# A change to a kernel

A Trainium2 kernel in raw Bass. Each change is traced through the code before it is run; then its result is given, and at the end why.

## The inputs

From the reference program:

~~~python
kernel_name = 'mk_cond_resid_d4_seqx_r4_44df15'
~~~

The reference program's inputs, by name, type and shape:

~~~text
x: float32 [8, 512, 256]
cond_1024: float32 [8, 256]
L0_cond_Wx: float32 [256, 256]
L0_cond_Wh: float32 [256, 256]
L0_cond_b: float32 [256]
L1_cond_Wx: float32 [256, 1024]
L1_cond_Wh: float32 [256, 1024]
L1_cond_b: float32 [1024]
L2_cond_w_q: float32 [256, 256]
L2_cond_b_q: float32 [256]
L2_cond_w_k: float32 [256, 256]
L2_cond_b_k: float32 [256]
L2_cond_w_v: float32 [256, 256]
L2_cond_b_v: float32 [256]
L2_cond_w_o: float32 [256, 256]
L2_cond_b_o: float32 [256]
L2_cond_w_f1: float32 [256, 1024]
L2_cond_b_f1: float32 [1024]
L2_cond_w_f2: float32 [1024, 256]
L2_cond_b_f2: float32 [256]
L2_cond_w_ada: float32 [256, 1536]
L2_cond_b_ada: float32 [1536]
L3_cond_gate_w: float32 [768, 4]
L3_cond_gate_b: float32 [4]
L3_cond_time_w: float32 [256, 8]
L3_cond_time_b: float32 [8]
L3_cond_ew1: float32 [4, 256, 1024]
L3_cond_eb1: float32 [4, 1024]
L3_cond_ew2: float32 [4, 1024, 256]
L3_cond_eb2: float32 [4, 256]
L3_cond_sw1: float32 [256, 1024]
L3_cond_sb1: float32 [1024]
L3_cond_sw2: float32 [1024, 256]
L3_cond_sb2: float32 [256]
~~~

## The kernel

This version passes the check below. Parts that the changes do not touch are left out, as marked.

~~~python
import math
from contextlib import ExitStack
import numpy as np
import concourse.bass as bass
from concourse import mybir
fp32 = mybir.dt.float32
fp16 = mybir.dt.float16
bf16 = mybir.dt.bfloat16
u32 = mybir.dt.uint32
ALU = mybir.AluOpType
ACT = mybir.ActivationFunctionType
AX = mybir.AxisListType
P = 128
NB, T, D = 8, 512, 256
KC = D // P
CH = 16
NCH = T // CH
H, HD = 16, 16
FF = 1024
FC = FF // P
E, TOPK = 4, 2
NQ = T // P
EPS = 1e-7
MAXT = float(np.float32(1.0 - 1e-5))
ATMAX = math.atanh(MAXT)
beta = lambda a, b: math.exp(math.lgamma(a) + math.lgamma(b) - math.lgamma(a + b))
TO_HEADS = beta(HD / 2, 0.5) / beta(D / 2, 0.5)
FROM_HEADS = 1.0 / TO_HEADS
SEG = T // 3
SEGS = [(0, SEG), (SEG, 2 * SEG), (2 * SEG, T)]
HALF_WAY = FC + 3
STEPS = (1 + TOPK) * FC
GROUP_ENDS = (FC - 1, HALF_WAY - 1, 2 * FC - 1, STEPS - 1)
class Signal:
    def __init__(self, nc, ctx, name, per=1):
        self.sem, self.per = ctx.enter_context(nc.semaphore(name)), per
    def at(self, round_, n=None):
        return self.sem, round_ * self.per + (self.per if n is None else n)
class Chain:
    def __init__(self, nc, ctx, name):
        self.sem, self.n = ctx.enter_context(nc.semaphore(name)), 0
    def link(self, ins):
        ins.then_inc(self.sem, 1)
# ... lines 44 to 257 stand in the diff
    with nc.Block() as block:
        @block.gpsimd
        def _(pool):
            for name in R.TOTAL:
                pool.wait_ge(sem[name], R.TOTAL[name])
                pool.sem_inc(sem[name], -R.TOTAL[name])
class Weights:
    def __init__(self, nc, ctx, A):
        sb = lambda n, s, d=fp32: ctx.enter_context(nc.sbuf_tensor(n, s, d))
        self.loads, self.loaded = [], ctx.enter_context(nc.semaphore("weights_loaded"))
        self.of = {}
        for name, shape in (("wqkv", [P, KC, 3 * D]), ("wo", [P, KC, D]), ("wf1", [P, KC, FF]), ("wf2", [P, FC, D]),
                            ("sw1", [P, KC, FF]), ("sw2", [P, FC, D]), ("gate_w", [P, 3 * KC, E]),
                            ("bf1", [P, FC]), ("sb1", [P, FC]), ("segs", [P, 3, NQ]), ("I", [P, P])):
            self.of[name] = sb("W_" + name, shape)
            self.loads.append((self.of[name][tuple([slice(None)] * len(shape))], A[name]))
        for name, width in (("bqkv", 3 * D), ("bo", D), ("bf2", D), ("sb2", D)):
            self.of[name] = sb("W_" + name, [P, width])
            self.loads.append((self.of[name][:, :], A[name].partition_broadcast(P)))
        self.gateb = sb("gateb", [1, E])
        self.loads.append((self.gateb[:, :], A["gate_b"]))
        self.modrow = sb("modrow", [1, NB, 2 * E])
class Conditioning:
    def __init__(self, nc, mem, A, W):
        sb = lambda n, s: mem.enter_context(nc.sbuf_tensor(n, s, fp32))
        self.wada, self.cond, self.timew = sb("wada", [P, KC, 6 * D]), sb("cond2", [P, KC, NB]), sb("timew", [P, KC, 2 * E])
        self.bada, self.silu, self.timeb = sb("bada", [NB, 6 * D]), sb("silu", [P, KC, NB]), sb("timeb", [1, 2 * E])
        for dst, src in ((self.wada[:, :, :], A["w_ada"]), (self.cond[:, :, :], A["condT"]), (self.timew[:, :, :], A["time_w"]),
                         (self.bada[:, :], A["b_ada"].partition_broadcast(NB)), (self.timeb[:, :], A["time_b"])):
            W.loads.append((dst, src))
def conditioning(nc, ctx, C, W, ada_dram, ada_out):
    with ExitStack() as mem:
        ps = [mem.enter_context(nc.psum_tensor(f"psA{i}", [P, 512], fp32)) for i in range(4)]
        ada = C.bada
        ada_ps, ada_done, sigmoid, silu_done, mod_ps = (Signal(nc, ctx, n) for n in ("ada_ps", "ada_done", "sigmoid", "silu_done", "mod_ps"))
        own = Chain(nc, ctx, "own_cond")
        with nc.Block() as block:
            @block.tensor
            def _(pe):
                for j in range(3):
                    for k in range(KC):
                        last = pe.matmul(ps[j][0:NB, :], C.cond[:, k, :], C.wada[:, k, j * 512:(j + 1) * 512], start=k == 0, stop=k == KC - 1)
                    last.then_inc(ada_ps.sem, 1)
                pe.wait_ge(silu_done.sem, 1)
                for b in range(NB):
                    for k in range(KC):
                        last = pe.matmul(ps[3][0:1, b * 2 * E:(b + 1) * 2 * E], C.silu[:, k, b:b + 1], C.timew[:, k, :], start=k == 0, stop=k == KC - 1)
                last.then_inc(mod_ps.sem, 1)
            @block.scalar
            def _(act):
                act.activation(C.silu[:, :, :], C.cond[:, :, :], ACT.Sigmoid).then_inc(sigmoid.sem, 1)
            @block.vector
            def _(dve):
                for j in range(3):
                    dve.wait_ge(ada_ps.sem, j + 1)
                    own.link(dve.tensor_tensor(ada[:, j * 512:(j + 1) * 512], ps[j][0:NB, :], C.bada[:, j * 512:(j + 1) * 512], ALU.add))
                dve.wait_ge(own.sem, own.n)
                for j in (1, 4):
                    dve.tensor_scalar(ada[:, j * D:(j + 1) * D], ada[:, j * D:(j + 1) * D], 1.0, None, ALU.add).then_inc(ada_done.sem, 1)
# ... lines 317 to 319 left out
                own.link(dve.tensor_tensor(W.modrow[:, :, :], ps[3][0:1, 0:NB * 2 * E].rearrange("p (b e) -> p b e", b=NB),
                                           C.timeb[:, :].unsqueeze(1).to_broadcast([1, NB, 2 * E]), ALU.add))
# ... lines 322 to 325 left out
            def _(sp):
                sp.wait_ge(ada_done.sem, 2)
                sp.dma_start(ada_dram, ada[:, :]).then_inc(ada_out.sem, 16)
                sp.wait_ge(ada_out.sem, 16)
class Stage:
    SIGNALS = {
# ... lines 332 to 337 left out
        "x_hi": 1, "ss": 7, "ratio": 2, "z": 2, "zT_hi": 1, "qkv": NQ, "qk": 2 * NQ, "lo": 2 * NQ, "splT_dve": 5, "oT": 4, "O": 4,
# ... lines 339 to 342 left out
    def __init__(self, nc, ctx, mem, W):
        sb = lambda n, s, d=fp32: mem.enter_context(nc.sbuf_tensor(n, s, d))
        self.nc, self.W, self.modrow, self.gateb = nc, W.of, W.modrow, W.gateb
        self.PS = [mem.enter_context(nc.psum_tensor(f"bank{i}", [P, 2, 512], fp32)) for i in range(4)]
        self.ada = sb("adab", [P, 6, D])
        self.ew1, self.ew2 = [sb(f"ew1_{i}", [P, KC, FF]) for i in range(TOPK)], [sb(f"ew2_{i}", [P, FC, D]) for i in range(TOPK)]
        self.x3, self.x3T = sb("x3", [P, NQ, D]), sb("x3T", [P, KC, T])
        self.exp_scratch = sb("exp_scratch", [P, 1])
        self.hidden, self.weighted = sb("hidden", [P, 3, T]), sb("weighted", [P, NQ, D])
        self.eb2, self.eb1 = [sb(f"eb2_{i}", [P, D]) for i in range(TOPK)], sb("eb1s", [P, TOPK, FC])
        self.xT = sb("xT", [P, KC, T])
        self.x, self.x1, self.z, self.w = sb("x", [P, NQ, D]), sb("x1", [P, NQ, D]), sb("z", [P, NQ, D]), sb("w_", [P, NQ, D])
        self.zT = sb("zT", [P, KC, T])
        self.big = sb("big", [P, 2 * 2048])
        self.qkv = self.big[:, 0:NQ * 3 * D].rearrange("p (q a h d) -> p q a h d", q=NQ, a=3, h=H)
        self.spl, self.splT = sb("spl", [P, 2, NQ, H, 4, HD], fp16), sb("splT", [P, 2, H // 2, T], fp16)
# ... lines 359 to 361 left out
        self.oT = self.spl[:, 0].rearrange("p q h s d -> p (q h s d)").bitcast(fp32).rearrange("p (g t) -> p g t", g=H // 4)
        self.O = self.spl[:, 1].rearrange("p q h s d -> p (q h s d)").bitcast(fp32).rearrange("p (q h d) -> p q h d", q=NQ, h=H)
        self.xin = self.big[:, 0:KC * T].rearrange("p (k t) -> p k t", k=KC)
        self.pflat = self.pexp[:, :, :, :].rearrange("p a b c -> p (a b c)")
        self.st6, self.mv, self.acc, self.S = sb("st6", [P, NQ, 6]), sb("mv", [P, NQ, 2]), sb("acc", [P, 8, NQ]), sb("S", [P, 24, NQ])
# ... lines 367 to 370 left out
        self.ones, self.half, self.mhalf = sb("ones_", [P, P]), sb("half", [P, NQ * 3]), sb("mhalf", [P, NQ])
# ... lines 372 to 380 left out
    def y_bank(self, q):
        return self.bank(6 + q // 2)[:, (q % 2) * D:(q % 2 + 1) * D]
def stage_constants(nc, ctx, M):
    halves, own = Signal(nc, ctx, "vt_zero"), Signal(nc, ctx, "vt_one")
    with nc.Block() as block:
        @block.gpsimd
        def _(pool):
            pool.memset(M.ones[:, :], 1.0)
            pool.memset(M.half[:, :], 0.5)
# ... lines 390 to 395 left out
        def _(dve):
            dve.tensor_copy(M.I16[:, :], M.W["I"][:, :])
def tensor_batch(pe, M, b, front, experts):
    e, bank, W, I = b - 1, M.bank, M.W, M.W["I"]
    at = lambda name, round_, n=None: M.sig[name].at(round_, n)
    def up(i):
        if not experts:
            return
        n, m = divmod(i, FC)
# ... lines 405 to 413 left out
    def down(i):
        if not experts:
            return
        n, m = divmod(i, FC)
# ... lines 418 to 425 left out
        for q in range(NQ):
            last = pe.matmul(M.y_bank(q), M.hidden[:, i % 3, q * P:(q + 1) * P], M.expert(n)[1][:, m, :],
                             start=opens and q % 2 == 0, stop=closes, skip_group_check=True)
# ... lines 429 to 434 left out
    def transposes(src, banks, done):
        for k in range(KC):
            for q in range(NQ):
                last = pe.transpose(bank(banks[k])[:, q * P:(q + 1) * P], src[:, q, k * P:(k + 1) * P], I[:, :])
            last.then_inc(M.sem(done), 1)
# ... lines 440 to 446 left out
    if front:
        pe.wait_ge(*at("x2_in", b))
        for q in range(NQ):
            for k in range(KC):
                columns = bank(q // 2)[:, (q % 2) * D:(q % 2 + 1) * D].rearrange("p (j k u) -> p j k u", k=KC, u=32)[:, :, k, :]
                last = pe.transpose(columns, M.xin[:, k, q * P:(q + 1) * P], I[:, :])
# ... lines 453 to 459 left out
    if front:
# ... lines 461 to 466 left out
        for q in range(NQ):
            b0, b1 = (0, 1) if q % 2 == 0 else (2, 3)
            if q >= 2:
                pe.wait_ge(*at("qkv", b, q - 1))
            for (lo, hi), bk in (((0, 512), b0), ((512, 768), b1)):
# ... lines 472 to 475 left out
    if front:
        for a in (0, 1):
            if a:
                down(HALF_WAY - 2)
            for hp2 in range(H // 4):
                v16 = bank(hp2).bitcast(fp16)
                for q in range(NQ):
# ... lines 483 to 488 left out
                    for j in range(2):
                        hp = 2 * hp2 + j
                        src = M.spl[:, a, q, 2 * hp:2 * hp + 2].rearrange("p h s d -> p (h s d)")
                        last = pe.transpose(v16[:, j * 512 + q * P:j * 512 + (q + 1) * P], src, M.I16[:, :])
                last.then_inc(M.sem("splT_ps"), 1)
        down(HALF_WAY - 1)
        units = [(g, kc) for g in range(H // 4) for kc in range(NQ)]
        def scores(n):
            g, kc = units[n]
            for pr in range(2):
                if n:
                    pe.wait_ge(*at("exps", b, 2 * (n - 1) + pr + 1))
                elif pr == 0:
                    pe.wait_ge(*at("splT_act", b))
                    pe.wait_ge(*at("splT_dve", b))
                for j in range(2):
                    hp, rows = 2 * g + pr, slice(64 * j, 64 * j + 64)
                    last = pe.matmul(bank(2 * pr + j), M.splT[rows, 1, hp, kc * P:(kc + 1) * P], M.splT[rows, 0, hp, :], start=True, stop=True)
                last.then_inc(M.sem("scores"), 1)
        def values(n):
            g, kc = units[n]
# ... lines 510 to 514 left out
            if kc == 0 and g >= 2:
                pe.wait_ge(*at("oT", b, g - 1))
            for j in range(4):
                last = pe.matmul(bank(4 + g % 2)[32 * j:32 * j + 32, :], M.vt[:, kc, 4 * g + j, :], M.pexp[:, n % 2, j, :],
                                 start=kc == 0, stop=kc == NQ - 1, tile_position=(0, 32 * j))
            last.then_inc(M.sem("av"), 1)
        def back(g):
            if g == 0 and experts:
                pe.wait_ge(*at("y_dve", e))
            pe.wait_ge(*at("oT", b, g + 1))
            if g >= 2:
                pe.wait_ge(*at("O", b, g - 1))
            for q in range(NQ):
                last = pe.transpose(bank(6 + g % 2)[:, q * P:(q + 1) * P], M.oT[:, g, q * P:(q + 1) * P], I[:, :])
            last.then_inc(M.sem("O_ps"), 1)
        scores(0)
        for n, (g, kc) in enumerate(units):
            if n + 1 < len(units):
# ... lines 533 to 541 left out
    if front:
# ... lines 543 to 547 left out
        for q in range(NQ):
            for k in range(KC):
                last = pe.matmul(bank(2 + q // 2)[:, (q % 2) * D:(q % 2 + 1) * D], M.zT[:, k, q * P:(q + 1) * P], W["wo"][:, k, :], start=k == 0, stop=k == KC - 1)
# ... lines 551 to 556 left out
    if front:
        pe.wait_ge(*at("zsT_lo", b))
        pe.wait_ge(*at("zsT_hi", b))
        def second(m):
            pe.wait_ge(*at("u", b, m + 1))
            for q in range(NQ):
                last = pe.matmul(bank(2 + q // 2)[:, (q % 2) * D:(q % 2 + 1) * D], M.uT[:, m, q * P:(q + 1) * P], W["wf2"][:, m, :],
                                 start=(m == 0 and q % 2 == 0), stop=m == FC - 1, skip_group_check=True)
# ... lines 565 to 575 left out
        for q in range(NQ):
            last = pe.matmul(bank(0)[:, q:q + 1], M.xT[:, 0, q * P:(q + 1) * P], M.ones[:, 0:1], start=q == 0, stop=True, skip_group_check=True)
# ... lines 578 to 581 left out
    if front:
        pe.wait_ge(*at("x_out", b))
        transposes(M.x1, (0, 1), "x3T_ps")
def vector_batch(dve, M, b, front, experts):
    e, bank, S, acc, hs, W, z = b - 1, M.bank, M.S, M.acc, M.hs, M.W, M.z
# ... lines 587 to 590 left out
    G = lambda i, m=8: M.gr[:, 8 * i:8 * i + m]
# ... lines 592 to 597 left out
    def gate_input():
        up(dve.tensor_tensor(M.x3[:, :, :], M.x1[:, :, :], W["sb2"][:, :].unsqueeze(1).to_broadcast([P, NQ, D]), ALU.add), "x3_moved")
# ... lines 600 to 607 left out
        Gc.link(dve.tensor_scalar(M.gi[:, 0, :], M.gi[:, 0, :], 1.0 / T, None, ALU.mult))
        up(dve.tensor_scalar(M.gi[:, 1:3, :], M.gi[:, 1:3, :], 1.0 / (T - SEG), None, ALU.mult), "gate_in")
    def gate_logits():
        dve.wait_ge(*at("logits", e))
        Gc.link(dve.tensor_tensor(G(0, E), bank(2)[0:1, 0:E], M.gateb[:, :], ALU.add))
        dve.wait_ge(Gc.sem, Gc.n)
        Gc.link(dve.tensor_tensor(G(0, E), G(0, E), M.modrow[:, e, 0:E], ALU.mult))
        dve.wait_ge(Gc.sem, Gc.n)
        Gc.link(dve.tensor_tensor(G(0, E), G(0, E), M.modrow[:, e, E:2 * E], ALU.add))
        dve.wait_ge(Gc.sem, Gc.n)
        Gc.link(dve.memset(G(2), -1.0))
        up(dve.tensor_reduce(G(1, 1), G(0, E), AX.X, ALU.max, negate=True), "l_max")
    def gate_softmax():
        dve.wait_ge(*at("l_exp", e))
        Gc.link(dve.tensor_reduce(G(3, 1), G(2, E), AX.X, ALU.add))
# ... lines 623 to 799 left out
    if front:
# ... lines 801 to 804 left out
        for q in range(NQ):
            b0, b1 = (0, 1) if q % 2 == 0 else (2, 3)
            flat = M.qkv[:, q].rearrange("p a h d -> p (a h d)")
            dve.wait_ge(*at("qkv_ps", b, q + 1))
            C.link(dve.scalar_tensor_tensor(flat[:, 0:512], bank(b0)[:, 0:512], S[:, 1, q:q + 1], W["bqkv"][:, 0:512], ALU.mult, ALU.add))
            up(dve.scalar_tensor_tensor(flat[:, 512:768], bank(b1)[:, 0:256], S[:, 1, q:q + 1], W["bqkv"][:, 512:768], ALU.mult, ALU.add), "qkv")
# ... lines 811 to 839 left out
        for q in range(NQ):
# ... lines 841 to 843 left out
            for a in (0, 1):
                dst = M.spl[:, a, q].rearrange("p h (s t) d -> p h s t d", t=2)
                hi = [dst[:, :, 0, :, :], dst[:, :, :, 0, :]][a]
                lo = [dst[:, :, 1, :, :], dst[:, :, :, 1, :]][a]
# ... lines 848 to 857 left out
    if front:
# ... lines 859 to 861 left out
        for g in range(H // 4):
            dve.wait_ge(*at("av", b, NQ * (g + 1)))
            up(dve.tensor_copy(M.oT[:, g, :], bank(4 + g % 2)), "oT")
# ... lines 865 to 867 left out
        sqv = M.big[:, 0:NQ * D].rearrange("p (q h d) -> p q h d", q=NQ, h=H)
# ... lines 869 to 898 left out
        mobius_sum(M.x1, 0)
        dve.wait_ge(C.sem, C.n)
        statistics(M.x1, range(NQ))
        moments()
        log_norm(at("pow", b, 7), at("log", b, 2))
        normalise(M.x1, at("pow", b, 8))
# ... lines 905 to 912 left out
        for m in range(1, FC):
# ... lines 914 to 916 left out
            up(dve.tensor_tensor(M.xT[:, 0, :], M.big[:, 0:T] if m == 1 else M.xT[:, 0, :], M.big[:, m * T:(m + 1) * T], ALU.add), "u_ss")
# ... lines 918 to 924 left out
        mobius_products((2, 3), W["bf2"], 5, M.x1, 1)
        mobius_factors(at("pow", b, 11), 1)
        mobius_sum(M.x1, 1)
        dve.wait_ge(C.sem, C.n)
        up(dve.tensor_tensor(M.x1[:, :, :], M.x1[:, :, :], M.x[:, :, :], ALU.add), "x_out")
        dve.wait_ge(*at("x3T_ps", b, 2))
        up(dve.tensor_copy(M.x3T[:, 1, :], bank(1)), "x3T_hi")
def scalar_batch(act, M, b, front, experts):
    e, bank, S, acc, hs, W, z, big = b - 1, M.bank, M.S, M.acc, M.hs, M.W, M.z, M.big
# ... lines 934 to 936 left out
    def hidden(*chunks):
        if not experts:
            return
        for i in chunks:
            n, m = divmod(i, FC)
# ... lines 942 to 946 left out
            up(act.activation(M.hidden[:, i % 3, :], bank(4 + i % 2), ACT.Gelu_apprx_tanh, bias=M.expert(n)[2][:, m:m + 1]), "hidden")
    def outputs(group):
        if not experts:
            return
        n = GROUP_ENDS[group] // FC
        act.wait_ge(*at("edown", e, GROUP_ENDS[group] + 1))
        if group:
            act.wait_ge(*at("y", e, NQ * group))
# ... lines 955 to 958 left out
    def squares(src, row, where, q, raises=None):
        ins = act.activation(big[:, (where + q) * D:(where + q + 1) * D], src[:, q, :], ACT.Square, accum_out=acc[:, row, q:q + 1])
# ... lines 961 to 966 left out
    if experts:
        act.wait_ge(*at("l_max", e))
        up(act.activation(M.gr[:, 16:16 + E], M.gr[:, 0:E], ACT.Exp, bias=M.gr[:, 8:9]), "l_exp")
# ... lines 970 to 974 left out
    if front:
# ... lines 976 to 989 left out
        for q in range(NQ):
            for a in (0, 1):
                dst = M.spl[:, a, q].rearrange("p h (s t) d -> p h s t d", t=2)
                hi = [dst[:, :, 0, :, :], dst[:, :, :, 0, :]][a]
# ... lines 994 to 1012 left out
        up(act.activation(big[:, 0:NQ * D].rearrange("p (q h d) -> p q h d", q=NQ, h=H), M.O[:, :, :, 0:HD], ACT.Square), "o_sq")
# ... lines 1014 to 1020 left out
    if front:
# ... lines 1022 to 1034 left out
        up(act.activation(S[:, 12, :], S[:, 11, :], ACT.Tanh), "tanh")
# ... lines 1036 to 1051 left out
        for m in range(FC):
            act.wait_ge(*at("u_ps", b, m + 1))
            up(act.activation(M.uT[:, m, :], bank(m % 2), ACT.Identity, bias=W["bf1"][:, m:m + 1]), "u")
            act.wait_ge(*at("u", b, m + 1))
            up(act.activation(big[:, m * T:(m + 1) * T], M.uT[:, m, :], ACT.Square), "u_sq")
# ... lines 1057 to 1066 left out
        up(act.activation(S[:, 12, :], S[:, 11, :], ACT.Tanh), "tanh")
        act.wait_ge(*at("pq", b, 2))
        for q in range(NQ):
            up(act.activation(z[:, q, :], M.x1[:, q, :], ACT.Identity, scale=S[:, 17, q:q + 1]), "xp")
# ... lines 1071 to 1077 left out
def gpsimd_batch(pool, M, b, front, experts):
    e, S, acc = b - 1, M.S, M.acc
# ... lines 1080 to 1084 left out
    def add_outputs(group):
        if experts:
            for q in range(NQ):
                if group == 0 and q == 0:
                    pool.wait_ge(*at("x3_bias", e))
                if group == 1:
                    pool.wait_ge(*at("y_dve", e, q + 1))
                else:
                    pool.wait_ge(*at("y_act", e, NQ * (0, 0, 1, 2)[group] + q + 1))
                if group:
                    pool.wait_ge(*at("y", e, NQ * (group - 1) + q + 1))
                pool.tensor_tensor(M.x3[:, q, :], M.x3[:, q, :], M.weighted[:, q, :], ALU.add).then_inc(M.sem("y"), 1)
    root = M.half[:, 0:NQ]
    two_roots = M.half[:, 0:2 * NQ].rearrange("p (a q) -> p a q", a=2)
# ... lines 1099 to 1101 left out
    power(S[:, 20:23, :].rearrange("p a q -> p q a"), acc[:, 4:7, :].rearrange("p a q -> p q a"),
          M.half[:, 0:3 * NQ].rearrange("p (q a) -> p q a", a=3), "ss", 3)
# ... lines 1104 to 1114 left out
def sync_batch(sp, M, A, b, front, experts, x2_dram, ada_dram, out):
    e = b - 1
    at = lambda name, round_, n=None: M.sig[name].at(round_, n)
    if front:
        sp.dma_start(M.ada[:, :, :].rearrange("p j d -> p (j d)"), ada_dram[b:b + 1, :].rearrange("o n -> (o n)").partition_broadcast(P)).then_inc(M.sem("ada_in"), 16)
        sp.dma_start(M.xin, x2_dram[:, :, b, :]).then_inc(M.sem("x2_in"), 16)
    if experts:
        sp.wait_ge(*at("idx", e))
        index = [sp.value_load(M.gidx[:, s:s + 1], min_val=0, max_val=E - 1) for s in range(TOPK)]
        for s, ei in enumerate(index):
            sp.dma_start(M.eb2[s][:, :], A["eb2"][bass.ds(ei, 1), :].rearrange("o n -> (o n)").partition_broadcast(P)).then_inc(M.sem("eb_in"), 16)
            sp.dma_start(M.eb1[:, s, :], A["eb1d"][bass.ds(ei, 1)].rearrange("o p n -> p (o n)")).then_inc(M.sem("eb_in"), 16)
        for s, ei in enumerate(index):
            sp.dma_start(M.ew1[s][:, :, :], A["ew1"][bass.ds(ei, 1)].rearrange("o p k n -> p (o k) n")).then_inc(M.sem(f"ew1_in_{s}"), 16)
            sp.dma_start(M.ew2[s][:, :, :], A["ew2"][bass.ds(ei, 1)].rearrange("o p k n -> p (o k) n")).then_inc(M.sem(f"ew2_in_{s}"), 16)
        sp.wait_ge(*at("y", e))
        sp.dma_start(out[e].rearrange("(q p) d -> p q d", p=P), M.x3[:, :, :]).then_inc(M.sem("out"), 16)
        sp.wait_ge(*at("out", e))
def program(nc, A, out):
    with ExitStack() as ctx:
        ada_dram = nc.dram_tensor("ada_scratch", (NB, 6 * D), fp32, kind="Internal").ap()
        x2_dram = nc.dram_tensor("x2_scratch", (P, KC, NB, T), fp32, kind="Internal").ap()
        ada_out = Signal(nc, ctx, "ada_out")
        W = Weights(nc, ctx, A)
        with ExitStack() as early:
            C = Conditioning(nc, early, A, W)
            with ExitStack() as mem:
                R = Recurrence(nc, mem)
                recurrences(nc, R, A, W, x2_dram)
            conditioning(nc, ctx, C, W, ada_dram, ada_out)
        with ExitStack() as mem:
            M = Stage(nc, ctx, mem, W)
            stage_constants(nc, ctx, M)
            for b in range(NB + 1):
                front, experts = b < NB, b > 0
                with nc.Block() as block:
                    @block.tensor
                    def _(pe):
                        tensor_batch(pe, M, b, front, experts)
                    @block.vector
                    def _(dve):
                        vector_batch(dve, M, b, front, experts)
                    @block.scalar
                    def _(act):
                        scalar_batch(act, M, b, front, experts)
                    @block.gpsimd
                    def _(pool):
                        gpsimd_batch(pool, M, b, front, experts)
                    @block.sync
                    def _(sp):
                        sync_batch(sp, M, A, b, front, experts, x2_dram, ada_dram, out)
def kernel(**inputs):
    import numpy as np
    import concourse.bacc as bacc
    from concourse.bass_utils import run_bass_kernel_spmd
    f = {n: np.ascontiguousarray(a) for n, a in inputs.items()}
    L2 = lambda n: f["L2_cond_" + n]
# ... lines 1172 to 1177 stand in the diff
    token = np.arange(T).reshape(NQ, P).T
# ... lines 1179 to 1187 stand in the diff
        "wo": rows(L2("w_o")), "bo": L2("b_o"), "wf1": rows(L2("w_f1")), "bf1": cols(L2("b_f1")),
        "wf2": rows(L2("w_f2")), "bf2": L2("b_f2"), "w_ada": rows(L2("w_ada")), "b_ada": L2("b_ada"),
        "gate_w": rows(L3("gate_w")), "gate_b": L3("gate_b")[None, :], "time_w": rows(L3("time_w")), "time_b": L3("time_b")[None, :],
        "ew1": np.stack([rows(L3("ew1")[e]) for e in range(E)]), "ew2": np.stack([rows(L3("ew2")[e]) for e in range(E)]),
        "eb1": np.stack([cols(L3("eb1")[e]) for e in range(E)], axis=1), "eb1d": np.stack([cols(L3("eb1")[e]) for e in range(E)]),
        "eb2": L3("eb2"),
        "sw1": rows(L3("sw1")), "sb1": cols(L3("sb1")), "sw2": rows(L3("sw2")), "sb2": L3("sb2"),
    }
    arrays = {n: np.ascontiguousarray(a) for n, a in arrays.items()}
    nc = bacc.Bacc("TRN2", target_bir_lowering=False, num_devices=1)
    A = {n: nc.dram_tensor("in_" + n, a.shape, mybir.dt.from_np(a.dtype), kind="ExternalInput").ap() for n, a in arrays.items()}
    out = nc.dram_tensor("out_x", (NB, T, D), fp32, kind="ExternalOutput").ap()
    program(nc, A, out)
    r = run_bass_kernel_spmd(nc, [{"in_" + n: a for n, a in arrays.items()}], core_ids=[0])
    return r.results[0]["out_x"]
~~~

## The check

Each version is built for the chip and then run in the instruction-level simulator with its race detector on. The run must end, and the outputs must be finite and agree with the reference within bounds. A version can fail by a data race, a semaphore race, a deadlock, NaN or inf, wrong values, a read of memory that it has not written, or a refusal by the build. The simulator fills memory that was never written with NaN and refuses most reads of bytes that still belong to an earlier tile.

## Change 1, to the kernel above

~~~diff
--- before.py
+++ after.py
@@ -44,214 +44,222 @@
         self.n += 1
         return ins
 class Recurrence:
-    FIRST, LAST = {"rnn": 0, "lstm": 2, "xw1": 1, "xw0": 0, "load": 1, "store": 3}, {"rnn": NCH, "lstm": NCH + 2, "xw1": NCH + 1, "xw0": NCH - 1, "load": NCH - 1, "store": NCH + 2}
-    TOTAL = {"FI": T, "G": T, "OR": T + 2 * CH, "X1": 4 * NCH, "X0": NCH,
+    LAG = 12
+    TOTAL = {"FI": T, "G": T, "OR": T + LAG, "X1": T // 4, "X0": T // 4,
              "sFI": T, "tG": T, "sO": T, "tR": T, "tC": T,
-             "w": T, "c": T, "cT": T, "oT": T, "hL": T, "RT": T, "E1": 4 * NCH, "E0": NCH, "x1": T // 4, "x2": T // 4,
+             "fiT": T, "gT": T, "rT": T, "w": T, "c": T, "oT": T, "hL": T, "E1": T // 4, "E0": T // 4, "x1": T // 4, "x2": T // 4,
              "x_in_0": 16 * NCH // 2, "x_in_1": 16 * NCH // 2, "x2_st_0": 16 * NCH // 2, "x2_st_1": 16 * NCH // 2,
-             "ld_rnn": 32, "ld_rnn_h": 64, "ld_lstm": 48, "zeroed": 7}
+             "ld_wx0": 16, "ld_wh0": 16, "ld_pick": 16, "ld_bias": 16, "ld_r": 16, "ld_h": 16, "ld_lstm": 32, "zeroed": 2}
     def __init__(self, nc, mem):
         sb = lambda n, s, d=fp32: mem.enter_context(nc.sbuf_tensor(n, s, d))
         ps = lambda n, w: mem.enter_context(nc.psum_tensor(n, [P, 512], fp32))[:, 0:w]
         self.xc, self.x1, self.x2 = ([sb(f"{n}_{par}", [P, KC, CH * NB]) for par in range(2)] for n in ("xc", "x1c", "x2c"))
-        self.wx0, self.wh0 = sb("wx0", [P, KC, 4, D // 4]), sb("wh0", [P, KC, 4, D // 4])
-        self.wx1, self.wh1 = sb("wx1", [P, KC, 4, D]), sb("wh1", [P, KC, 4, D])
-        self.b0, self.b1 = sb("b0", [P, 4, D // 4]), sb("b1", [P, 4, D])
-        self.xw = [sb(f"xw_{par}", [P, 4, D + D // 4]) for par in range(2)]
-        self.ident = sb("ident", [P, P])
-        self.hL, self.RT = sb("hL", [P, KC, CH, NB]), sb("RT", [P, CH, KC, 32])
-        self.sFI, self.gw, self.cc = sb("sFI", [P, 2, 64, 2]), sb("gw", [P, 64, 2]), sb("cc", [P, 64, 2])
-        self.sO, self.tR = sb("sO", [P, 64]), sb("tR", [P, 64])
-        self.cT, self.oT = sb("cT", [P, KC, 32]), sb("oT", [P, KC, 32])
+        self.wx0, self.wx1 = sb("wx0", [P, KC, 4, D // 4]), sb("wx1", [P, KC, 4, D])
+        self.wh = sb("wh", [P, KC, 4, D + D // 4])
+        self.bias = sb("bias", [P, D + D // 4])
+        self.xw = [sb(f"xw_{par}", [P, D + D // 4]) for par in range(2)]
+        self.pick = sb("pick", [P, 4, P])
+        self.RH = sb("RH", [P, CH, KC, 2 * NB])
+        self.FIT, self.GT, self.RT = sb("FIT", [P, 2 * KC, 32]), sb("GT", [P, KC, 32]), sb("RT", [P, KC, 32])
+        self.sFI, self.gw, self.cc = sb("sFI", [P, 2, KC * NB, 2]), sb("gw", [P, KC * NB, 2]), sb("cc", [P, KC * NB, 2])
+        self.sO, self.oT = sb("sO", [P, 64]), sb("oT", [P, KC, 32])
         self.tC = sb("tC", [P, KC, NB])
-        self.psFI, self.psG, self.psOR = ps("psFI", 128), ps("psG", 64), ps("psOR", 128)
-        self.psX = [ps(f"psX{i}", D) for i in range(2)]
+        self.psFI, self.psG, self.psOR = ps("psFI", 128), ps("psG", 64), [ps(f"psOR{i}", 128) for i in range(2)]
+        self.psX, self.psY = [ps(f"psX{i}", D) for i in range(2)], ps("psY", 64)
         self.sem = {n: mem.enter_context(nc.semaphore(n)) for n in self.TOTAL}
-    def does(self, what, c):
-        return self.FIRST[what] <= c < self.LAST[what]
 def recurrences(nc, R, A, W, x2_dram):
-    hL, RT, sem, does = R.hL, R.RT, R.sem, R.does
-    ROUNDS = NCH + 2
-    strip = lambda bank, j: bank[32 * j:32 * j + NB, :]
+    sem, LAG, PIECES = R.sem, R.LAG, T // 4
+    SLOTS = T + LAG
+    rnn = lambda i: i < T
+    lstm = lambda i: i >= LAG
     rows = lambda j: slice(32 * j, 32 * j + 32)
-    blocks = lambda t: t[:, :, :].rearrange("p k b -> p (k b)")
-    F_I, G_, O_R, R_ = slice(0, 128), slice(128, 192), slice(192, 320), slice(256, 320)
+    flat = lambda t: t[:, :, :].rearrange("p k b -> p (k b)")
+    F_I, G_, O_, R_, O_R = slice(0, 128), slice(128, 192), slice(192, 256), slice(256, 320), slice(192, 320)
     first_scan, second_scan = (lambda t: t[:, :, 0]), (lambda t: t[:, :, 1])
+    R_STATE, H_STATE = slice(0, NB), slice(NB, 2 * NB)
+    piece_of = lambda tiles, q: tiles[(q // 4) % 2][:, :, (q % 4) * 32:(q % 4) * 32 + 32]
     with nc.Block() as block:
         @block.tensor
         def _(pe):
-            def inject(bank, s, xw, cols):
-                for j in range(4):
-                    pe.matmul(strip(bank, j), R.ident[:, s * NB:(s + 1) * NB], xw[:, j, cols], start=True, stop=False,
-                              tile_position=(0, 32 * j), skip_group_check=True)
-            def products(bank, h, wh, cols):
+            def inject(bank, i, cols):
+                pe.matmul(bank, R.pick[:, i % 4, :], R.xw[(i // 4) % 2][:, cols], start=True, stop=False, skip_group_check=True)
+            def products(bank, state, width, cols):
                 for k in range(KC):
                     for j in range(4):
-                        last = pe.matmul(strip(bank, j), h(k), wh[:, k, j, cols], start=False, stop=k == KC - 1,
+                        last = pe.matmul(bank[32 * j:32 * j + width, :], state(k), R.wh[:, k, j, cols], start=False, stop=k == KC - 1,
                                          tile_position=(0, 32 * j), skip_group_check=True)
                 return last
             def input_products(bank, x, k, wx):
-                for g in range(4):
-                    last = pe.matmul(bank[rows(g), :], x[:, k, g * 32:(g + 1) * 32], wx, start=k == 0, stop=k == KC - 1,
-                                     tile_position=(0, 32 * g), skip_group_check=True)
+                for j in range(4):
+                    last = pe.matmul(bank[rows(j), :], x[:, k, :], wx(k, j), start=k == 0, stop=k == KC - 1,
+                                     tile_position=(0, 32 * j), skip_group_check=True)
                 return last
-            wx0 = lambda k: R.wx0[:, k, :, :].rearrange("p j u -> p (j u)")
+            wx0 = lambda k, j: R.wx0[:, k, j, :]
+            pe.wait_ge(sem["ld_wx0"], 16)
             pe.wait_ge(sem["x_in_0"], 16)
-            pe.wait_ge(sem["ld_rnn"], 32)
             for k in range(KC):
-                last = input_products(R.psX[0], R.xc[0], k, wx0(k))
+                last = input_products(R.psY, piece_of(R.xc, 0), k, wx0)
             last.then_inc(sem["X0"], 1)
-            pe.wait_ge(sem["zeroed"], 7)
-            pe.wait_ge(sem["ld_rnn_h"], 64)
-            for c in range(ROUNDS):
-                rnn, lstm, xw = does("rnn", c), does("lstm", c), R.xw[c % 2]
-                for s in range(CH):
-                    m, n, turn = c * CH + s, (c - 2) * CH + s, (s - 1) % CH
-                    if s == 0 and rnn:
-                        pe.wait_ge(sem["E0"], c + 1)
-                    if s == 0 and lstm:
-                        pe.wait_ge(sem["E1"], 4 * (c - 1))
-                    if lstm:
-                        if n:
-                            pe.wait_ge(sem["sFI"], n)
-                        inject(R.psFI, s, xw, F_I)
-                        if n:
-                            pe.wait_ge(sem["tG"], n)
-                        inject(R.psG, s, xw, G_)
-                    if 0 < m <= T:
-                        pe.wait_ge(sem["tR"], m)
-                    if lstm and not rnn:
-                        pe.wait_ge(sem["sO"], n)
-                    if lstm:
-                        inject(R.psOR, s, xw, O_R)
-                        if n:
-                            pe.wait_ge(sem["hL"], n)
-                        state = lambda k: hL[:, k, turn, :]
-                        products(R.psFI, state, R.wh1, slice(0, 128)).then_inc(sem["FI"], 1)
-                        products(R.psG, state, R.wh1, slice(128, 192)).then_inc(sem["G"], 1)
-                        last = products(R.psOR[:, 0:64], state, R.wh1, slice(192, 256))
-                    else:
-                        inject(R.psOR[:, 64:128], s, xw, R_)
-                    if rnn:
-                        if m:
-                            pe.wait_ge(sem["RT"], m)
-                        last = products(R.psOR[:, 64:128], lambda k: RT[:, turn, k, 0:NB], R.wh0, slice(0, 64))
-                    last.then_inc(sem["OR"], 1)
-                    if does("xw1", c) and 1 <= s <= 8:
-                        piece, k = divmod(s - 1, KC)
-                        if s == 1 and c == 1:
-                            pe.wait_ge(sem["ld_lstm"], 48)
-                        if s == 1:
-                            pe.wait_ge(sem["x1"], c * CH // 4)
-                        if k == 0 and piece >= 2:
-                            pe.wait_ge(sem["E1"], 4 * (c - 1) + piece - 1)
-                        last = input_products(R.psX[piece % 2], R.x1[(c - 1) % 2], k, R.wx1[:, k, piece, :])
-                        if k == KC - 1:
-                            last.then_inc(sem["X1"], 1)
-                    if does("xw0", c) and s in (9, 10):
-                        if s == 9:
-                            pe.wait_ge(sem[f"x_in_{(c + 1) % 2}"], 16 * ((c + 1) // 2 + 1))
-                        if s == 9 and does("xw1", c):
-                            pe.wait_ge(sem["E1"], 4 * (c - 1) + 3)
-                        last = input_products(R.psX[0], R.xc[(c + 1) % 2], s - 9, wx0(s - 9))
-                        if s == 10:
-                            last.then_inc(sem["X0"], 1)
+            pe.wait_ge(sem["ld_pick"], 16)
+            pe.wait_ge(sem["ld_wh0"], 16)
+            pe.wait_ge(sem["ld_r"], 16)
+            pe.wait_ge(sem["ld_h"], 16)
+            for i in range(SLOTS):
+                g, s, n = i // 4, i % 4, i - LAG
+                before, psOR = R.RH[:, (i - 1) % CH], R.psOR[i % 2]
+                if lstm(i):
+                    if n:
+                        pe.wait_ge(sem["fiT"], n)
+                    if s == 0:
+                        pe.wait_ge(sem["E1"], g - LAG // 4 + 1)
+                    inject(R.psFI, i, F_I)
+                    if n:
+                        pe.wait_ge(sem["gT"], n)
+                    inject(R.psG, i, G_)
+                q, part = (i - 6) // 4, (i - 6) % 4
+                if 0 <= q < PIECES:
+                    half, k = divmod(part, KC)
+                    if part == 0:
+                        pe.wait_ge(sem["x1"], q + 1)
+                        if q == 0:
+                            pe.wait_ge(sem["ld_lstm"], 32)
+                        if q >= 2:
+                            pe.wait_ge(sem["E1"], q - 1)
+                    last = input_products(R.psX[q % 2][:, half * 128:(half + 1) * 128], piece_of(R.x1, q), k,
+                                          lambda k, j: R.wx1[:, k, j, half * 128:(half + 1) * 128])
+                    if part == 3:
+                        last.then_inc(sem["X1"], 1)
+                if g + 1 < PIECES and s < KC:
+                    if s == 0:
+                        pe.wait_ge(sem["E0"], g + 1)
+                        if (g + 1) % 4 == 0 or g == 0:
+                            chunk = (g + 1) // 4
+                            pe.wait_ge(sem[f"x_in_{chunk % 2}"], 16 * (chunk // 2 + 1))
+                    last = input_products(R.psY, piece_of(R.xc, g + 1), s, wx0)
+                    if s == KC - 1:
+                        last.then_inc(sem["X0"], 1)
+                if 2 <= i and rnn(i - 2):
+                    pe.wait_ge(sem["rT"], i - 1)
+                if lstm(i - 2):
+                    pe.wait_ge(sem["sO"], n - 1)
+                if s == 0 and rnn(i):
+                    pe.wait_ge(sem["E0"], g + 1)
+                if lstm(i) and rnn(i):
+                    inject(psOR, i, O_R)
+                elif rnn(i):
+                    inject(psOR[:, 64:128], i, R_)
+                else:
+                    inject(psOR[:, 0:64], i, O_)
+                if lstm(i):
+                    if n:
+                        pe.wait_ge(sem["hL"], n)
+                    h = lambda k: before[:, k, H_STATE]
+                    products(R.psFI, h, NB, F_I).then_inc(sem["FI"], 1)
+                    products(R.psG, h, NB, G_).then_inc(sem["G"], 1)
+                if 0 < i <= T:
+                    pe.wait_ge(sem["tR"], i)
+                both = lambda k: before[:, k, :]
+                if lstm(i) and rnn(i):
+                    last = products(psOR, both, 2 * NB, O_R)
+                elif rnn(i):
+                    last = products(psOR[:, 64:128], lambda k: before[:, k, R_STATE], NB, R_)
+                else:
+                    last = products(psOR[:, 0:64], both, 2 * NB, O_)
+                last.then_inc(sem["OR"], 1)
         @block.vector
         def _(dve):
-            group = lambda t, s: t[:, :, (s - 3) * NB:(s + 1) * NB].rearrange("p k (t b) -> p k t b", b=NB)
-            xw0_to = lambda xw: xw[:, :, R_]
-            for bank in (R.psFI, R.psG, R.psOR):
-                dve.memset(bank, 0.0).then_inc(sem["zeroed"], 1)
-            for t in (R.sFI, R.gw, R.cc, R.tR):
-                dve.memset(t[tuple([slice(None)] * len(t.shape))], 0.0).then_inc(sem["zeroed"], 1)
-            dve.wait_ge(sem["ld_rnn_h"], 64)
+            dve.memset(R.sFI[:, :, :, :], 0.0).then_inc(sem["zeroed"], 1)
+            dve.memset(R.cc[:, :, :], 0.0).then_inc(sem["zeroed"], 1)
+            by_step = lambda t: t.rearrange("p k (t b) -> p k t b", b=NB)
+            four_steps = lambda i, state: R.RH[:, i % CH - 3:i % CH + 1, :, state].rearrange("p t k b -> p k t b")
             dve.wait_ge(sem["X0"], 1)
-            dve.tensor_tensor(xw0_to(R.xw[0]), R.psX[0].rearrange("p (j u) -> p j u", j=4), R.b0[:, :, :], ALU.add).then_inc(sem["E0"], 1)
-            for c in range(ROUNDS):
-                rnn, lstm = does("rnn", c), does("lstm", c)
-                for s in range(CH):
-                    m, n = c * CH + s, (c - 2) * CH + s
-                    if lstm:
-                        dve.wait_ge(sem["sFI"], n + 1)
-                        dve.tensor_tensor(second_scan(R.gw), R.sFI[:, 0, :, 1], second_scan(R.cc), ALU.mult).then_inc(sem["w"], 1)
-                        dve.wait_ge(sem["tG"], n + 1)
-                        dve.wait_ge(sem["w"], n + 1)
-                        dve.tensor_tensor_scan(R.cc[:, :, :].rearrange("p u i -> p (u i)"), R.sFI[:, 1, :, :].rearrange("p u i -> p (u i)"),
-                                               R.gw[:, :, :].rearrange("p u i -> p (u i)"), 0.0, ALU.mult, ALU.add).then_inc(sem["c"], 1)
-                        dve.wait_ge(sem["c"], n + 1)
-                        dve.transpose(blocks(R.cT), second_scan(R.cc)).then_inc(sem["cT"], 1)
-                        dve.wait_ge(sem["sO"], n + 1)
-                        dve.transpose(blocks(R.oT), R.sO[:, :]).then_inc(sem["oT"], 1)
-                    if rnn:
-                        dve.wait_ge(sem["tR"], m + 1)
-                        dve.transpose(blocks(RT[:, s]), R.tR[:, :]).then_inc(sem["RT"], 1)
-                    if lstm:
-                        dve.wait_ge(sem["tC"], n + 1)
-                        dve.wait_ge(sem["oT"], n + 1)
-                        dve.tensor_tensor(hL[:, :, s, :], R.oT[:, :, 0:NB], R.tC[:, :, :], ALU.mult).then_inc(sem["hL"], 1)
-                    if s % 4 == 3:
-                        if lstm:
-                            if s == 3 and c >= 4:
-                                dve.wait_ge(sem[f"x2_st_{c % 2}"], 16 * ((c - 2) // 2))
-                            dve.wait_ge(sem["hL"], n + 1)
-                            dve.tensor_tensor(R.x2[c % 2][:, :, :].rearrange("p k (b t) -> p k t b", t=CH)[:, :, s - 3:s + 1, :],
-                                              group(R.x1[c % 2], s), hL[:, :, s - 3:s + 1, :], ALU.add).then_inc(sem["x2"], 1)
-                        if rnn:
-                            dve.wait_ge(sem["RT"], m + 1)
-                            if lstm:
-                                dve.wait_ge(sem["x2"], (n + 1) // 4)
-                            dve.tensor_tensor(group(R.x1[c % 2], s), group(R.xc[c % 2], s),
-                                              RT[:, s - 3:s + 1, :, 0:NB].rearrange("p t k b -> p k t b"), ALU.add).then_inc(sem["x1"], 1)
-                    if does("xw1", c) and s in (2, 4, 6, 8):
-                        piece = s // 2 - 1
-                        dve.wait_ge(sem["X1"], 4 * (c - 1) + piece + 1)
-                        dve.tensor_tensor(R.xw[(c - 1) % 2][:, piece, 0:D], R.psX[piece % 2], R.b1[:, piece, :], ALU.add).then_inc(sem["E1"], 1)
-                    if does("xw0", c) and s == 10:
-                        dve.wait_ge(sem["X0"], c + 2)
-                        dve.tensor_tensor(xw0_to(R.xw[(c + 1) % 2]), R.psX[0].rearrange("p (j u) -> p j u", j=4), R.b0[:, :, :], ALU.add).then_inc(sem["E0"], 1)
+            dve.wait_ge(sem["ld_bias"], 16)
+            dve.tensor_tensor(R.xw[0][:, R_], R.psY, R.bias[:, R_], ALU.add).then_inc(sem["E0"], 1)
+            for i in range(SLOTS):
+                g, s, n, turn = i // 4, i % 4, i - LAG, i % CH
+                if lstm(i):
+                    dve.wait_ge(sem["FI"], n + 1)
+                    dve.transpose(flat(R.FIT), R.psFI).then_inc(sem["fiT"], 1)
+                    dve.wait_ge(sem["G"], n + 1)
+                    dve.transpose(flat(R.GT), R.psG).then_inc(sem["gT"], 1)
+                    dve.wait_ge(sem["sFI"], n + 1)
+                    dve.tensor_tensor(second_scan(R.gw), second_scan(R.sFI[:, 0]), second_scan(R.cc), ALU.mult).then_inc(sem["w"], 1)
+                    dve.wait_ge(sem["w"], n + 1)
+                    dve.wait_ge(sem["tG"], n + 1)
+                    dve.tensor_tensor_scan(R.cc[:, :, :].rearrange("p u i -> p (u i)"), R.sFI[:, 1].rearrange("p u i -> p (u i)"),
+                                           R.gw[:, :, :].rearrange("p u i -> p (u i)"), 0.0, ALU.mult, ALU.add).then_inc(sem["c"], 1)
+                    dve.wait_ge(sem["sO"], n + 1)
+                    dve.transpose(flat(R.oT), R.sO[:, :]).then_inc(sem["oT"], 1)
+                if lstm(i):
+                    dve.wait_ge(sem["tC"], n + 1)
+                    dve.wait_ge(sem["oT"], n + 1)
+                    dve.tensor_tensor(R.RH[:, turn, :, H_STATE], R.oT[:, :, NB:2 * NB], R.tC[:, :, :], ALU.mult).then_inc(sem["hL"], 1)
+                if rnn(i):
+                    dve.wait_ge(sem["OR"], i + 1)
+                    dve.transpose(flat(R.RT), R.psOR[i % 2][:, 64:128]).then_inc(sem["rT"], 1)
+                if s == 0 and 1 <= g <= PIECES:
+                    q = g - 1
+                    dve.wait_ge(sem["tR"], i)
+                    if q >= 8:
+                        dve.wait_ge(sem["x2"], q - 7)
+                    dve.tensor_tensor(by_step(piece_of(R.x1, q)), by_step(piece_of(R.xc, q)), four_steps(i - 1, R_STATE), ALU.add).then_inc(sem["x1"], 1)
+                if s == 1 and 2 <= g < PIECES + 2:
+                    dve.wait_ge(sem["X1"], g - 1)
+                    dve.tensor_tensor(R.xw[(g + 1) % 2][:, 0:D], R.psX[g % 2], R.bias[:, 0:D], ALU.add).then_inc(sem["E1"], 1)
+                if s == 2 and g + 1 < PIECES:
+                    dve.wait_ge(sem["X0"], g + 2)
+                    dve.tensor_tensor(R.xw[(g + 1) % 2][:, R_], R.psY, R.bias[:, R_], ALU.add).then_inc(sem["E0"], 1)
+                if s == 3 and g >= LAG // 4:
+                    q = g - LAG // 4
+                    chunk = q // 4
+                    dve.wait_ge(sem["hL"], n + 1)
+                    if q % 4 == 0 and chunk >= 2:
+                        dve.wait_ge(sem[f"x2_st_{chunk % 2}"], 16 * (chunk // 2))
+                    dve.tensor_tensor(R.x2[chunk % 2][:, :, :].rearrange("p k (b t) -> p k t b", t=CH)[:, :, (q % 4) * 4:(q % 4) * 4 + 4, :],
+                                      by_step(piece_of(R.x1, q)), four_steps(i, H_STATE), ALU.add).then_inc(sem["x2"], 1)
         @block.scalar
         def _(act):
-            for dst, src in ((R.wx1, "wx1"), (R.wh1, "wh1")):
-                act.dma_start(dst[:, :, :, :], A[src]).then_inc(sem["ld_lstm"], 16)
-            act.dma_start(R.b1[:, :, :].rearrange("p j u -> p (j u)"), A["b1"].partition_broadcast(P)).then_inc(sem["ld_lstm"], 16)
-            for c in range(ROUNDS):
-                rnn, lstm = does("rnn", c), does("lstm", c)
-                for s in range(CH):
-                    m, n = c * CH + s, (c - 2) * CH + s
-                    if lstm:
-                        act.wait_ge(sem["FI"], n + 1)
-                        act.activation(R.sFI[:, :, :, 1], R.psFI.rearrange("p (i u) -> p i u", i=2), ACT.Sigmoid).then_inc(sem["sFI"], 1)
-                        act.wait_ge(sem["G"], n + 1)
-                        act.activation(first_scan(R.gw), R.psG, ACT.Tanh).then_inc(sem["tG"], 1)
-                        act.wait_ge(sem["OR"], m + 1)
-                        act.activation(R.sO[:, :], R.psOR[:, 0:64], ACT.Sigmoid).then_inc(sem["sO"], 1)
-                    if rnn:
-                        act.wait_ge(sem["OR"], m + 1)
-                        act.activation(R.tR[:, :], R.psOR[:, 64:128], ACT.Tanh).then_inc(sem["tR"], 1)
-                    if lstm:
-                        act.wait_ge(sem["cT"], n + 1)
-                        act.activation(R.tC[:, :, :], R.cT[:, :, 0:NB], ACT.Tanh).then_inc(sem["tC"], 1)
+            act.dma_start(R.wh[:, :, :, R_], A["wh0"]).then_inc(sem["ld_wh0"], 16)
+            act.dma_start(R.bias[:, :], A["bias"]).then_inc(sem["ld_bias"], 16)
+            act.dma_start(R.RH[:, CH - 1, :, R_STATE], A["condP"]).then_inc(sem["ld_r"], 16)
+            act.dma_start(R.wx1[:, :, :, :], A["wx1"]).then_inc(sem["ld_lstm"], 16)
+            act.dma_start(R.wh[:, :, :, 0:D], A["wh1"]).then_inc(sem["ld_lstm"], 16)
+            by_block = lambda t: t.rearrange("p (k b) -> p k b", k=KC)
+            for i in range(SLOTS):
+                n = i - LAG
+                if lstm(i):
+                    act.wait_ge(sem["fiT"], n + 1)
+                    if n == 0:
+                        act.wait_ge(sem["zeroed"], 2)
+                    act.activation(R.sFI[:, :, :, 1].rearrange("p g (k b) -> p (g k) b", k=KC), R.FIT[:, :, 0:NB], ACT.Sigmoid).then_inc(sem["sFI"], 1)
+                    act.wait_ge(sem["gT"], n + 1)
+                    act.activation(by_block(first_scan(R.gw)), R.GT[:, :, 0:NB], ACT.Tanh).then_inc(sem["tG"], 1)
+                    act.wait_ge(sem["OR"], i + 1)
+                    act.activation(R.sO[:, :], R.psOR[i % 2][:, 0:64], ACT.Sigmoid).then_inc(sem["sO"], 1)
+                    act.wait_ge(sem["c"], n + 1)
+                    act.activation(R.tC[:, :, :], by_block(second_scan(R.cc)), ACT.Tanh).then_inc(sem["tC"], 1)
+                if rnn(i):
+                    act.wait_ge(sem["rT"], i + 1)
+                    act.activation(R.RH[:, i % CH, :, R_STATE], R.RT[:, :, 0:NB], ACT.Tanh).then_inc(sem["tR"], 1)
         @block.sync
         def _(sp):
             sp.dma_start(R.xc[0][:, :, :], A["xT"][0]).then_inc(sem["x_in_0"], 16)
-            sp.dma_start(R.wx0[:, :, :, :], A["wx0"]).then_inc(sem["ld_rnn"], 16)
-            sp.dma_start(R.ident[:, :], A["ident"]).then_inc(sem["ld_rnn"], 16)
-            sp.dma_start(R.wh0[:, :, :, :], A["wh0"]).then_inc(sem["ld_rnn_h"], 16)
-            sp.dma_start(R.b0[:, :, :].rearrange("p j u -> p (j u)"), A["b0"].partition_broadcast(P)).then_inc(sem["ld_rnn_h"], 16)
-            sp.dma_start(RT[:, CH - 1, :, 0:NB], A["condP"]).then_inc(sem["ld_rnn_h"], 16)
-            sp.dma_start(hL[:, :, CH - 1, :], A["condP"]).then_inc(sem["ld_rnn_h"], 16)
+            sp.dma_start(R.wx0[:, :, :, :], A["wx0"]).then_inc(sem["ld_wx0"], 16)
+            sp.dma_start(R.pick[:, :, :], A["pick"]).then_inc(sem["ld_pick"], 16)
+            sp.dma_start(R.RH[:, LAG - 1, :, H_STATE], A["condP"]).then_inc(sem["ld_h"], 16)
             sp.dma_start(R.xc[1][:, :, :], A["xT"][1]).then_inc(sem["x_in_1"], 16)
+            sp.wait_ge(sem["ld_lstm"], 32)
             for dst, src in W.loads:
                 sp.dma_start(dst, src).then_inc(W.loaded, 16)
-            for c in range(ROUNDS + 1):
-                if does("load", c):
-                    sp.wait_ge(sem["x1"], c * CH // 4)
-                    sp.dma_start(R.xc[(c + 1) % 2][:, :, :], A["xT"][c + 1]).then_inc(sem[f"x_in_{(c + 1) % 2}"], 16)
-                if c >= 3:
-                    done = c - 3
-                    sp.wait_ge(sem["x2"], (done + 1) * CH // 4)
+            for c in range(1, NCH + 2):
+                if c >= 2:
+                    done = c - 2
+                    sp.wait_ge(sem["x2"], 4 * (done + 1))
                     sp.dma_start(x2_dram[:, :, :, done * CH:(done + 1) * CH],
                                  R.x2[done % 2][:, :, :].rearrange("p k (b t) -> p k b t", t=CH)).then_inc(sem[f"x2_st_{done % 2}"], 16)
+                if c + 1 < NCH:
+                    sp.wait_ge(sem["x1"], 4 * c)
+                    sp.dma_start(R.xc[(c + 1) % 2][:, :, :], A["xT"][c + 1]).then_inc(sem[f"x_in_{(c + 1) % 2}"], 16)
             for par in range(2):
                 sp.wait_ge(sem[f"x2_st_{par}"], 16 * NCH // 2)
             sp.wait_ge(W.loaded, 16 * len(W.loads))
@@ -1172,6 +1180,8 @@
     L3 = lambda n: f["L3_cond_" + n]
     units = (64 * (np.arange(P) // 32) + np.arange(P) % 32)[:, None] + 32 * np.arange(KC)[None, :]
     figo = lambda a: np.stack([a[..., n * D:(n + 1) * D].reshape(*a.shape[:-1], 4, D // 4) for n in (1, 0, 3, 2)], axis=-2).reshape(*a.shape[:-1], 4, D)
+    row, col = np.arange(P)[:, None], np.arange(P)[None, :]
+    pick = np.stack([(row // 32 == col // 32) & (row % 32 == NB * t + col % NB) & (col % 32 < 2 * NB) for t in range(4)], axis=1).astype(np.float32)
     strips = lambda a: a.reshape(*a.shape[:-1], 4, D // 4)
     rows = lambda a: a.reshape(-1, P, a.shape[-1]).transpose(1, 0, 2)
     cols = lambda a: a.reshape(-1, P).T
@@ -1179,9 +1189,10 @@
     arrays = {
         "xT": f["x"].transpose(2, 1, 0)[units].reshape(P, KC, NCH, CH * NB).transpose(2, 0, 1, 3),
         "condT": rows(f["cond_1024"].T), "condP": f["cond_1024"].T[units],
-        "wx0": strips(f["L0_cond_Wx"])[units], "wh0": strips(f["L0_cond_Wh"])[units], "b0": f["L0_cond_b"],
-        "wx1": figo(f["L1_cond_Wx"])[units], "wh1": figo(f["L1_cond_Wh"])[units], "b1": figo(f["L1_cond_b"]).reshape(-1),
-        "ident": np.eye(P, dtype=np.float32), "I": np.eye(P, dtype=np.float32),
+        "wx0": strips(f["L0_cond_Wx"])[units], "wh0": strips(f["L0_cond_Wh"])[units],
+        "wx1": figo(f["L1_cond_Wx"])[units], "wh1": figo(f["L1_cond_Wh"])[units],
+        "bias": np.repeat(np.concatenate([figo(f["L1_cond_b"]), f["L0_cond_b"].reshape(4, D // 4)], axis=1), 32, axis=0),
+        "pick": pick, "I": np.eye(P, dtype=np.float32),
         "segs": np.stack([(token >= lo) & (token < hi) for lo, hi in SEGS], axis=1).astype(np.float32),
         "wqkv": rows(np.concatenate([L2("w_q"), L2("w_k"), L2("w_v")], axis=1)),
         "bqkv": np.concatenate([L2("b_q"), L2("b_k"), L2("b_v")]),
~~~

### Trace

1. Hunks in order.
- `Recurrence`: chunk lag becomes `LAG = 12` slots; `TOTAL` gains `fiT`, `gT`, `rT` and separate load names, drops `cT`, `RT`; `zeroed` is 2. New buffers: `wh` (320 columns), `bias`, `xw` [P,320], `pick`, `RH`, `FIT`, `GT`, `RT`, `oT`. PSUM: `psFI`, `psG`, two `psOR`, two `psX`, `psY`.
- PE stream: `pick` inject, `input_products` by strip, products reading `RH`.
- DVE: gates are transposed out of PSUM before the activations. ACT: works on transposed tiles and issues five DMAs. SP: loads and stores renumbered.
- Host: `pick`, `bias` added; `ident`, `b0`, `b1` removed.

2. Space. PSUM holds 1+1+2+2+1 = 7 banks of 8. SBUF shrinks: `xw` falls from 2×1280 to 2×320 words per partition and the two bias tiles from 1280 to 320, while `pick` adds 384 words over `ident`, and `RH` plus the small `RT` take 576 words against 1280 for old `hL` and `RT`. No space concern.

3. Totals. Slots run 0..523. `OR` rises each slot: 524 = T+LAG. `X1`: `i-6 = 4q+part`, last at i = 517, 128 pieces. `X0`/`E0`: one prologue plus g = 0..126, 128. `E1`: g = 2..129, 128. `x1`: g = 1..128, last i = 512. `x2`: g = 3..130, 128. `ld_lstm` has two DMAs and waits for 32; every other `ld_*` has one. All agree, so the clearing block ends.

4. Layout of the inject. `pick[row, t, col]` selects row 32j + 8t + b for columns 32j+b and 32j+8+b. Piece columns are (t b), 32 long, and `input_products` puts them on rows 32j..32j+31 with strip j's weights. Thus xw row 32j+8t+b is step t, batch b, strip j. The inject has M = 128, so all 128 partitions are written, with zeros where `col % 32 >= 16`. The transpose therefore reads no unwritten PSUM. `start=True` clears the bits and sets them again for the injected columns; products with `start=False` then add, as the Trainium skill's PSUM page states. `bias` is [4,320] repeated 32 times by strip, matching.

5. Gate layout. `FIT[32j+u, c, b]` is `psFI[32j+b, 32c+u]`, blocks being first gate k0,k1, second gate k0,k1. The output `"p g (k b) -> p (g k) b"` has g stride 32 and k stride 16, so the merge is regular. Scan pairs are (0,g) and (i,w): state becomes g, then i·g + w. Zeros in `sFI[...,0]` come from the memset; ACT waits `zeroed` 2 at n = 0, and DVE's later wait on `sFI` covers its own `cc` memset. Both halves of `gw` are written before the scan. `psFI`, `psG` sources are fp32 PSUM reads, which VectorE may do.

6. Could O or R take the wrong rows? `both` has columns 0:8 from r and 8:16 from h. R is read as `RT[:, :, 0:NB]`, rows 0..7; O as `oT[:, :, NB:2 * NB]`, rows 8..15. The other rows carry unused finite sums. At i = 12, `before` is slot 11: r from i = 11 and h from the `ld_h` load. At i = 0 it is slot 15, loaded under `ld_r`. Slots 513..523 read r of 496..506, old but written, and only in rows that O discards. Values hold.

7. xw indexing. At g, DVE writes `xw[(g + 1) % 2]` from `psX[g % 2]` after `X1 >= g-1`, i.e. piece q = g-2, consumed in group q+3 = g+1. Group 3 waits `E1 >= 1`; the middle group 60 waits 58, pieces 0..57, using piece 57; group 130 waits 128. The old contents were last injected at slot 4g-1; DVE at slot 4g+1 has passed an `OR` or `FI` wait later than that. The R columns, at s = 2, likewise.

8. `psX` halves. Half 1's `start=True` clears the bank's bits after half 0 has finished both k, and nothing accumulates onto half 0 later. Reuse waits `E1 >= q-1`, which is piece q-2 evacuated. `psY` reuse waits `E0 >= g+1`.

9. Do ACT and DVE collide on `psOR`? The PSUM page makes read against read on one bank × quadrant a collision. ACT reads columns 0:64 after `OR`; DVE reads 64:128 after `OR`. In slots with both, DVE passes `dve.wait_ge(sem["sO"], n + 1)` before the oT transpose, hence before the rT transpose. ACT's next read is of the other bank. PE's rewrite at i waits `rT >= i-1` and `sO >= n-1`, exactly slot i-2. Closed by these waits.

10. Single-buffer reuse. `FIT`/`GT`: DVE waited `sFI`, `tG` of the previous step. `RT`: rT at i needs `OR >= i+1`, and PE waited `tR >= i` first. `sFI`, `gw`: ACT passed `c` of step n-1 before writing step n. `tC`, `oT`, `sO`: the next step starts from `FI`, whose producer waited `hL`. `cc`: DVE waited `tC` before the next scan, and that wait also covers its own scan-to-`w` read.

11. `RH` ring. Slot 4q of r is rewritten at i = 4q+16; x1's read at i = 4q+4 is passed to PE by `x1 >= q+1` at i = 4q+6, well before. H rewrites at distance 16 follow the same `OR` chain. x2 reads h after `hL >= n+1`; x1 of q was awaited by PE, and DVE's `X1` wait brings that back. The x1 buffer at q ≥ 8 waits `x2 >= q-7`, so piece q-8 is consumed.

12. Chunk traffic. SP loads chunk c+1 after `x1 >= 4c`, when chunk c-1 is consumed by DVE and, through earlier `X0` waits, by PE. PE at g = 3 awaits `x_in_1` 16, at g = 7 `x_in_0` 32. The x2 rewrite of chunk 2 waits the store of chunk 0. At c, SP needs x2 of group 4c-2 before a load needed at group 4c+3: no cycle.

13. Could the slot order deadlock? PE slot i waits `fiT n`, `gT n`, `hL n`, `tR i`: all slot i-1 work. DVE at slot i waits `FI`, `G`, then `sFI`, `tG`, `sO`, `tC`; PE emits FI and G before waiting `tR`, then OR. ACT needs `OR` before `tC`; OR needs only tR of slot i-1, which follows rT at the end of DVE's slot i-1. X1 at slot 4q+9 precedes DVE's wait in that slot; X0 at 4g+1 precedes its wait at 4g+2. No cycle.

14. Initial loads and names. `wh1` is covered by `ld_lstm` 32 at i = 6, first used at i = 12; `wh0`, `pick`, `wx0` and `bias` have waits before first use. `condP` is [P,2,8], equal to both RH destinations. Removed array names have no printed reader left.

15. Forecast: no fault found. The riskiest new access is the two-engine read of one `psOR` bank, closed by the `sO` wait ahead of the rT transpose. Remaining doubt is the builder's acceptance of the PSUM-source transposes.

Verdict before the run: it passes the check (chance of passing: 84 in 100).

### Result

The version passed the check. It also gave the right result on a Trainium2 chip.

## Why change 1 passed

A near version failed with a data race:

~~~text
RaceCondition: Single-core race (core 0)
READ(RH) without proper synchronization with prior op WRITE(RH) which is Activation instruction #2517, but this READ is only synchronized with Activation instructions through #2516.
Prior Instruction I-35200 : ACT Activation wait:S[rT]>=512 out=[dt.float32@RH_set+480:[[512, 128], [16, 2], [1, 8]]] in=[dt.float32@RT_set:[[64, 128], [32, 2], [1, 8]], 0, 1, 0] func=ActivationFunctionType.Tanh  update:S[tR]++1
[cut]
~~~

From that version to this one:

~~~diff
--- before.py
+++ after.py
@@ -157,5 +157,5 @@
                     products(R.psFI, h, NB, F_I).then_inc(sem["FI"], 1)
                     products(R.psG, h, NB, G_).then_inc(sem["G"], 1)
-                if rnn(i) and i:
+                if 0 < i <= T:
                     pe.wait_ge(sem["tR"], i)
                 both = lambda k: before[:, k, :]
~~~

The most fragile place is the first slot after the recurrence ends. At i = 512, `rnn(i)` is false, yet the O branch still multiplies `both`, which takes r and h columns of `before`. That is ring slot 511 % 16 = 15, and its r part was written by ACT's tanh for i = 511.

The line that orders this is `if 0 < i <= T:` with `pe.wait_ge(sem["tR"], i)`: it still fires at 512 and waits for that tanh. The near version's `if rnn(i) and i:` stops at 511. Its other PE waits at 512 do not help: `rT >= 511` and `hL >= 500` do not cover the last tanh.

The message fits. The write waits `S[rT]>=512`, which is i = 511, and its offset 480 is 15 × 32 words. The read was synchronized only through #2516, one ACT instruction too early. The printed part of the message does not show the reader. In the printed code it can only be PE's O product at slot 512, because the other later read of those bytes, DVE's x1 addition, waits for `tR` to reach 512.

The deciding rule, from the message, is that a read needs synchronization with the prior write of its bytes. The code uses only rows `NB:2 * NB` of O, so r affects discarded rows. A wrong value from that race on a chip is therefore unlikely (not run).

The trace in hindsight. The forecast was right. Steps 9 to 11 carry most of the ordering, but the tail was not properly tested. Step 6 checks "Slots 513..523" and skips 512, the one slot of that tail whose r operand has just been written.

Step 13 is false in "PE slot i waits `fiT n`, `gT n`, `hL n`, `tR i`: all slot i-1 work": the `tR` wait exists only for i = 1..512, and the others only for i ≥ 13. Its "rT at the end of DVE's slot i-1" is also false: the x1, E1, E0 and x2 additions follow rT in the slots that have them. Step 1 is too broad in "gates are transposed out of PSUM before the activations" and in saying that ACT works on transposed tiles: ACT takes the O gate's sigmoid straight from `psOR`, and DVE transposes `sO` afterwards. Its list of new buffers also names `oT`, which the old code already had in the same shape. None of these changes the outcome.

The pass and the chip result settle step 15's doubt about transposes that read PSUM.

To carry over. When two recurrences share one ring and one product reads both states, test the first slot after one of them ends: the waits must cover the last write of the operand that is read, even where the result rows are discarded.
